# A change to a kernel

A Trainium2 kernel in raw Bass. Each change is traced through the code before it is run; then its result is given, and at the end why.

## The inputs

From the reference program:

~~~python
kernel_name = 'mk_decoder_preln_d2_seqx_r8_4beb38'
~~~

The reference program's inputs, by name, type and shape:

~~~text
x: float32 [4, 256, 256]
ctx_512: float32 [4, 1601, 64]
L0_attn_Wk: float32 [256, 256]
L0_attn_Wv: float32 [256, 256]
L0_attn_Wr: float32 [256, 256]
L0_attn_Wo: float32 [256, 256]
L0_attn_time_decay: float32 [16, 16]
L0_attn_time_first: float32 [16, 16]
L0_xattn_Wq: float32 [2048, 256]
L0_xattn_w_kc_q: float32 [16, 128, 192]
L0_xattn_w_kc_kv: float32 [16, 128, 64]
L0_xattn_W_qr: float32 [16, 192, 64]
L0_xattn_W_kr: float32 [16, 64, 64]
L0_xattn_Wo: float32 [256, 2048]
L0_ffn_gate_weight: float32 [8, 256]
L0_ffn_w1: float32 [8, 256, 256]
L0_ffn_w2: float32 [8, 256, 256]
L1_attn_w_qkv: float32 [3072, 256]
L1_attn_w_o: float32 [256, 2048]
L1_attn_qn_g: float32 [128]
L1_attn_qn_b: float32 [128]
L1_attn_kn_g: float32 [128]
L1_attn_kn_b: float32 [128]
L1_xattn_Wq: float32 [256, 256]
L1_xattn_Wkv_expand: float32 [512, 64]
L1_xattn_Wout: float32 [256, 256]
L1_ffn_router_w: float32 [16, 256]
L1_ffn_router_bias: float32 [16]
L1_ffn_Wu: float32 [16, 256, 128]
L1_ffn_Wg: float32 [16, 256, 128]
L1_ffn_Wd: float32 [16, 128, 256]
L1_ffn_Su: float32 [1, 256, 256]
L1_ffn_Sg: float32 [1, 256, 256]
L1_ffn_Sd: float32 [1, 256, 256]
~~~

## The kernel

This version passes the check below. Parts that the changes do not touch are left out, as marked.

~~~python
from contextlib import ExitStack
import numpy as np
import concourse.bass as bass
from concourse import mybir
P = 128
F32 = mybir.dt.float32
F32R = mybir.dt.float32r
BF16 = mybir.dt.bfloat16
U32 = mybir.dt.uint32
IndirectOffsetOnAxis = bass.IndirectOffsetOnAxis
ALU = mybir.AluOpType
ACT = mybir.ActivationFunctionType
AX = mybir.AxisListType.X
LN_EPS = 1e-5
B, T, C = 4, 256, 256
NT = B * T // P
KC = C // P
# ... lines 18 to 25 left out
E0, E1 = 8, 16
CAP0 = 160
SLOTS0 = E0 * CAP0
# ... lines 29 to 34 left out
class PsumBanks:
# ... lines 36 to 54 left out
    def filled(self, key):
        return self.filled_sem, self.jobs[key][0] + 1
    def emptied(self, key):
        by, n = self.jobs[key][1:3]
        return self.emptied_sem[by], n
    def take(self, key, by):
        self.taken[by] += 1
        assert self.jobs[key][1:3] == (by, self.taken[by]), (key, self.jobs[key], self.taken)
        return self.bank(key)
def decoder(nc, x, ctx_512, L0_attn_Wk, L0_attn_Wv, L0_attn_Wr, L0_attn_Wo, L0_attn_time_decay, L0_attn_time_first,
# ... lines 65 to 69 left out
    with ExitStack() as ctx:
# ... lines 71 to 73 left out
        def sem(name):
            return ctx.enter_context(nc.semaphore(name))
        X = sb("X", [P, NT, C])
# ... lines 77 to 84 left out
        def at(name, offset, shape, dt=F32):
            size = int(np.prod(shape[1:])) * 4
            assert offset + size <= room, (name, offset + size, room)
            return nc.alloc_sbuf_tensor_at(name, shape, dt, offset=arena + offset)
        HN_AT, HT_AT = at("HN", 168192, [P, NT, C]), at("HT", 176384, [P, KC, NT * P])
        HN_3, HT_3 = at("HN_3", 126976, [P, NT, C]), at("HT_3", 135168, [P, KC, NT * P])
        HN, HT = [HN_AT] * 6, [HT_AT] * 6
        HN[2], HT[2] = HN_3, HT_3
# ... lines 93 to 95 left out
        r_w = at("r_w", 0, [P, KC, B * T])
        r_wv = at("r_wv", 8192, [P, KC, B * T])
        r_sig = at("r_sig", 16384, [P, KC, B * T])
        r_num = at("r_num", 24576, [P, KC, B * T])
        r_den = at("r_den", 32768, [P, KC, B * T])
        r_decay = at("r_decay", 40960, [P, KC, B * T])
        r_ones = at("r_ones", 49152, [P, B * T])
# ... lines 103 to 105 left out
        KVR = at("KVR", 91168, [P, B, LT, D])
# ... lines 107 to 129 left out
        QALL = at("QALL", 0, [P, PAIRS, B, 2, T], F32R)
# ... lines 131 to 141 left out
        CTX = at("CTX", 151744, [P, PAIRS, B * T])
        CTXL = at("CTXL", 151744, [P, PAIRS, B * T], F32R)
        UL = at("UL", 184576, [P, PAIRS, C], F32R)
        g_nat = at("g_nat", 34816, [E0, C])
        g_T = at("g_T", 35840, [P, KC, E0])
        f_w1 = at("f_w1", 0, [P, E0, KC, C])
        f_w2 = at("f_w2", 16384, [P, E0, KC, C])
# ... lines 149 to 152 left out
        f_b = at("f_b", 40448, [P, NT, E1])
        f_v = at("f_v", 41472, [P, NT, E1])
        f_oh = at("f_oh", 42496, [P, NT, E1])
        f_oh2 = at("f_oh2", 43520, [P, NT, E1])
# ... lines 157 to 163 stand in the diff
        f_idx = at("f_idx", 46912, [P, NT], U32)
        f_xT = at("f_xT", 47104, [P, KC, SLOTS0])
        f_hT = at("f_hT", 57344, [P, 2, KC * CAP0])
        f_yg = at("f_yg", 159744, [P, NT, C])
        f_xg = at("f_xg", 168192, [P, SLOTS0 // P, C])
# ... lines 169 to 171 left out
        QKT = at("QKT", 0, [P, 20, B * T])
# ... lines 173 to 196 left out
        y_lat = at("y_lat", 159744, [P, B * 2, D])
# ... lines 198 to 202 left out
        y_latT = at("y_latT", 138240, [D, B, T])
        y_hm = at("y_hm", 142336, [P, 2])
        y_kr = at("y_kr", 86016, [P, KC, B * T])
        y_km = [at("y_km0", 94208, [P, 2, B * T]), at("y_km1", 18432, [P, 2, B * T])]
        y_q = at("y_q", 143360, [P, KC, B * T])
        PAD = 32
        y_v = at("y_v", 184576, [P, B, 2, H, PAD])
        y_ax = [at("y_ax0", 176384, [P, 2, B * T]), at("y_ax1", 151552, [P, 2, B * T])]
# ... lines 211 to 230 left out
        e_idx = at("e_idx", 53568, [P, 2 * NT], U32)
        e_qu = at("e_qu", 53632, [P, 2 * NT], U32)
# ... lines 233 to 238 left out
        e_ids = at("e_ids", 54144, [P, 32], U32)
        e_ef = at("e_ef", 54272, [P, 32])
        e_eid = at("e_eid", 54400, [P, 32], U32)
# ... lines 242 to 245 left out
        e_hs = at("e_hs", 102400, [P, 2, B * T])
# ... lines 247 to 254 left out
        xs1 = nc.dram_tensor("token_rows_6", [B * T, C], F32, kind="Internal").ap()
        ys1 = nc.dram_tensor("tile_results_6", [TILES1 * P, C], F32, kind="Internal").ap()
        filled = sem("bank_filled")
        emptied = {"act": sem("bank_emptied_by_act"), "dve": sem("bank_emptied_by_dve"),
                   "act_turned": sem("turned_bank_emptied_by_act"),
                   "dve_shared": sem("shared_bank_emptied_by_dve")}
        banks = PsumBanks(PS, filled, emptied)
# ... lines 262 to 272 left out
        moe0_loaded = sem("moe0_weights_loaded")
# ... lines 274 to 276 left out
        lat_loaded = sem("latent_weights_loaded")
        km_ready = sem("masked_keys_ready")
        v_cleared = sem("padded_values_cleared")
        wo_padded = sem("latent_output_weights_padded")
        moe1_loaded = sem("moe1_weights_loaded")
# ... lines 282 to 290 stand in the diff
        res_back = [sem(f"token_results_loaded_{t}") for t in range(NT)]
        router_loaded = sem("router_loaded")
        xs1_stored = sem("token_rows_stored")
        choice_ready = sem("two_choices_ready")
        onehot_ready = sem("slot_one_hots_ready")
# ... lines 296 to 309 left out
        hn_ready = sem("normalised_tiles")
# ... lines 311 to 365 left out
        UNITS = B * PAIRS
# ... lines 367 to 404 left out
        NEXT0 = [range(GROUP0[e] + 1 if e else 0, GROUP0[min(e + 1, E0 - 1)] + 1) for e in range(E0)]
# ... lines 406 to 417 left out
        def _(pe):
            def begin(key, by):
                ps = banks.claim(key, by)
                if banks.earlier(key) is not None:
                    pe.wait_ge(*banks.emptied(banks.earlier(key)))
                return ps
            def mm(o, a, b, start=True, stop=True, **kw):
                return nc.tensor.matmul(o, a, b, start=start, stop=stop, **kw)
            def turn(key, by, parts):
                ps = begin(key, by)
                c = 0
                for a in parts:
                    r, w = a.shape
                    last = nc.tensor.transpose(ps[0:w, c:c + r], a, ident[0:r, 0:r])
                    c += r
                last.then_inc(filled, 1)
            def turn_x(k, halves=range(2)):
                for g in halves:
                    pe.wait_ge(hn_ready, NT * k + 4 * (g + 1))
# ... lines 437 to 605 left out
            def turned_scores(u, blocks):
# ... lines 607 to 610 left out
                for lt in blocks:
# ... lines 612 to 614 left out
                    mm(ps, KL[b % 2][0:68, lt * P:lt * P + w], QM[u % 2][0:68, :], False, True).then_inc(st_full, 1)
            def context(u, blocks):
# ... lines 617 to 619 left out
                for lt in blocks:
# ... lines 621 to 623 left out
                    for h in range(2):
                        last = mm(CTX_BANK[h * D:(h + 1) * D, 0:T], KVR[0:w, b, lt, :],
                                  PW[c][0:w, j * HALF + h * T:j * HALF + (h + 1) * T], lt == 0, lt == LT - 1)
                    if j == 1 or lt == LT - 1:
                        last.then_inc(ctx_part, 1)
            def weight_sums(u):
                pe.wait_ge(acc_step, ADDS * (u + 1))
                ps = st_begin("sums", u)
                for h in range(2):
                    last = mm(ps[h * D:(h + 1) * D, 0:T], ones[:, 0:D], WS[u % 2][:, h * T:(h + 1) * T])
# ... lines 634 to 666 left out
            def attended(t):
# ... lines 668 to 677 left out
                ps = begin(("xo", t), "dve")
                split_product(ps[:, 0:C], [(context_high(b, p)[:, at_:at_ + P], CTXL[:, p, t * P:(t + 1) * P],
                                            weights_high(p), UL[:, p, :]) for p in range(PAIRS)]).then_inc(filled, 1)
            def turn_half(g):
                pe.wait_ge(hn_ready, NT * 2 + 4 * (g + 1))
                for kc in range(KC):
                    turn(("ht", 2, g, kc), "act" if g or kc else "dve",
                         [HN[2][:, 4 * g + i, kc * P:(kc + 1) * P] for i in range(4)])
            def logits0(g):
                for kc in range(KC):
                    pe.wait_ge(*banks.emptied(("ht", 2, g, kc)))
                ps = begin(("logits0", g), "dve")
                for i in range(4):
                    t = 4 * g + i
                    for kc in range(KC):
                        last = mm(ps[:, i * E0:(i + 1) * E0], HT[2][:, kc, t * P:(t + 1) * P], g_T[:, kc, :], kc == 0, kc == KC - 1)
                last.then_inc(filled, 1)
            def rank0():
                pe.wait_ge(mask_ready, NT - 1)
                ps = begin("rank0", "dve")
# ... lines 698 to 705 stand in the diff
                if e >= 1:
                    pe.wait_ge(*banks.emptied(("xg", GROUP0[e] - 1))) if GROUP0[e] else None
                if e == 0:
                    pe.wait_ge(experts_loaded, 32)
                ps = begin(("u0", e), "act")
                for it in range(KC):
                    for kc in range(KC):
                        last = mm(ps[:, it * CAP0:(it + 1) * CAP0], f_w1[:, e, kc, it * P:(it + 1) * P],
                                  f_xT[:, kc, e * CAP0:(e + 1) * CAP0], kc == 0, kc == KC - 1)
                last.then_inc(filled, 1)
            def down0(e):
                pe.wait_ge(*banks.emptied(("u0", e)))
                ps = begin(("d0", e), "dve")
                for i in range(2):
                    for it in range(KC):
                        o = it * CAP0 + i * CAP0 // 2
                        last = mm(ps[0:CAP0 // 2, i * C:(i + 1) * C], f_hT[:, e % 2, o:o + CAP0 // 2], f_w2[:, e, it, :],
                                  it == 0, it == KC - 1)
                last.then_inc(filled, 1)
            def qkv_weights(kc, groups=range(6)):
                pe.wait_ge(gqa_loaded, 32)
                for g in groups:
                    turn(("awT", kc, g), "act", [a_nat[:, 4 * g + i, kc * P:(kc + 1) * P] for i in range(4)])
            for t in range(2):
                attended(t)
            weight_sums(UNITS - 1)
            for t in range(2, 6):
# ... lines 733 to 739 stand in the diff
            pe.wait_ge(*banks.emptied(("gT", 1)))
            logits0(0)
            qkv_weights(0, range(0, 4))
            turn_half(1)
# ... lines 744 to 750 stand in the diff
                if e < E0:
                    for g in NEXT0[e]:
                        slots_turned(g)
                    up0(e)
# ... lines 755 to 758 left out
            def qkv(n):
                t, g = n // 6, n % 6
                ps = begin(("qkv", t, g), "dve" if g < 5 else "act")
                for kc in range(KC):
                    last = mm(ps, HT[3][:, kc, t * P:(t + 1) * P], a_wT[:, kc, g * HALF:(g + 1) * HALF], kc == 0, kc == 1)
                last.then_inc(filled, 1)
            def qk_turn(n):
                pe.wait_ge(qk_ready, n + 1)
                turn(("qkT", n), "act", [a_m1[:, n % 6, i * P:(i + 1) * P] for i in range(4)])
# ... lines 768 to 775 left out
            def softmax_units(tag, units, turnable, score, use):
                for k in range(len(units) + 4):
                    if k < len(units):
                        score(k, units[k])
                    if 3 <= k < len(units) + 3:
                        m = k - 3
                        pe.wait_ge(*turnable(m))
                        for kb in range(units[m][-1] + 1):
                            turn((tag, "pt", m, kb), "dve" if kb else "act_turned",
# ... lines 785 to 790 left out
            def mask(ps, st, heads):
                diagonal = ps[:, 0:heads * P * (st + 1)].rearrange("p (h k) -> p h k", h=heads)[:, :, st * P:(st + 1) * P]
                mm(diagonal, s_identb[:, :], s_maskb[:, :].unsqueeze(1).to_broadcast([P, heads, P]), True, False,
                   skip_group_check=True)
            def a_score(n, unit):
# ... lines 796 to 798 left out
                for i in range(st + 1):
                    ps = begin(("a", "s", n, i), "act")
                    heads = 4 // (st + 1)
                    mask(ps, st, heads)
                    for j in range(heads):
                        h = 4 * g + i * 2 + j
                        last = mm(ps[:, j * nk:(j + 1) * nk], QKT[:, h, tok], QKT[:, H + g, 2 * b * P:2 * b * P + nk], False,
                                  j == heads - 1, skip_group_check=True)
                    last.then_inc(filled, 1)
            def a_use(n, unit):
                b, g, st = unit
                ps = begin(("a", "o", n), "dve")
                for kb in range(st + 1):
                    last = mm(ps, a_v[:, 2 * b + kb, g * P:(g + 1) * P], s_pt[:, n % 2, kb, :], kb == 0, kb == st)
                last.then_inc(filled, 1)
            def latents():
                pe.wait_ge(lat_loaded, 16 * (4 + B))
                turn("ykvT", "act", [y_wkv[:, i, :] for i in range(4)])
                for g in range(2):
                    turn(("ylat", g), "act", [y_lat[:, 4 * g + i, :] for i in range(4)])
                turn("ywqT", "act", [y_wq[:, ot, kc * P:(kc + 1) * P] for kc in range(KC) for ot in range(KC)])
                for ct in range(KC):
                    for g in range(2):
                        pe.wait_ge(*banks.emptied(("ylat", g)))
                        ps = begin(("yk", ct, g), "act")
                        mm(ps, y_kvT[:, ct * P:(ct + 1) * P], y_latT[:, 2 * g:2 * g + 2, :]).then_inc(filled, 1)
                for b in range(B):
# ... lines 826 to 895 left out
            def rank1():
# ... lines 897 to 900 left out
                mm(ps[:, P:2 * P], ones[:, :], both).then_inc(filled, 1)
# ... lines 902 to 921 left out
            def tile_down(j):
                pe.wait_ge(*banks.emptied(("eh", j)))
                ps = begin(("ey", j), "act")
                mm(ps[:, 0:C], e_hT[:, j % 2, :], m_wd[:, bass.ds(of_tile[j], 1), :]).then_inc(filled, 1)
# ... lines 926 to 958 left out
        def _(act):
            steps = [0]
            def link(ins):
                steps[0] += 1
                ins.then_inc(act_step, 1)
                act.wait_ge(act_step, steps[0])
            def copy_out(key, dst, src=None):
                ps = banks.take(key, "act")
                act.wait_ge(*banks.filled(key))
                nc.scalar.activation(dst, src(ps) if src else ps, ACT.Copy).then_inc(emptied["act"], 1)
# ... lines 969 to 1076 left out
            def context_out(u):
                b, p = divmod(u, PAIRS)
                act.wait_ge(ctx_part, CHUNKS * (u + 1))
                nc.scalar.activation(CTX[:, p, b * T:(b + 1) * T], CTX_BANK[:, 0:T], ACT.Copy).then_inc(ctx_read, 1)
            def high_part(u):
                b, p = divmod(u, PAIRS)
                act.wait_ge(norm_done, u + 1)
                nc.scalar.activation(context_high(b, p), CTX[:, p, b * T:(b + 1) * T], ACT.Copy).then_inc(ch_ready, 1)
# ... lines 1085 to 1100 left out
            copy_out(("gT", 0), g_T[:, 0, :], lambda ps: ps[:, 0:E0])
            copy_out(("gT", 1), g_T[:, 1, :], lambda ps: ps[:, 0:E0])
            deviations(2, 1)
            for g in range(4):
                copy_out(("awT", 0, g), a_wT[:, 0, g * HALF:(g + 1) * HALF])
            for kc in range(KC):
                heads_out(2, 1, kc)
            for g in range(4, 6):
                copy_out(("awT", 0, g), a_wT[:, 0, g * HALF:(g + 1) * HALF])
            act.wait_ge(e_shift, 1)
            nc.scalar.activation(f_e[:, :, 0:E0], f_b[:, :, 0:E0], ACT.Exp).then_inc(e_exp, 1)
            for g in range(6):
                copy_out(("awT", 1, g), a_wT[:, 1, g * HALF:(g + 1) * HALF])
            for g in range(8):
# ... lines 1115 to 1122 stand in the diff
                    act.wait_ge(*banks.filled(("d0", e - 2)))
                nc.scalar.activation(f_hT[:, e % 2, :], ps[:, 0:KC * CAP0], ACT.Gelu).then_inc(emptied["act"], 1)
            for g in range(2):
                deviations(3, g)
            ht_out(3)
            ended(act, 3)
            def qk_out(n):
                t, g = n // 5, n % 5
                copy_out(("qkT", n), QKT[:, 4 * g:4 * g + 4, t * P:(t + 1) * P])
# ... lines 1132 to 1138 left out
            for n in range(5 * NT + 4):
# ... lines 1140 to 1151 left out
                if n % 5 == 0 and n >= 5 and n <= 5 * NT:
                    copy_out(("qkv", n // 5 - 1, 5), a_v[:, n // 5 - 1, :])
# ... lines 1154 to 1156 left out
            def softmax_units(tag, units, base_n, scale):
                for k in range(len(units) + 3):
                    if k >= 3:
# ... lines 1160 to 1163 left out
                        ps = banks.take(key, "act_turned")
                        act.wait_ge(*banks.filled(key))
                        nc.scalar.activation(s_pt[:, m % 2, 0, :], ps, ACT.Copy).then_inc(emptied["act_turned"], 1)
                    if k < len(units):
# ... lines 1168 to 1173 left out
                        for i in range(4 // per):
                            ps = banks.take((tag, "s", k, i), "act")
# ... lines 1176 to 1183 left out
            copy_out("ykvT", y_kvT[:, :], lambda ps: ps[0:D, :])
            for g in range(2):
                copy_out(("ylat", g), y_latT[:, 2 * g:2 * g + 2, :], lambda ps: ps[0:D, :])
            copy_out("ywqT", y_wqT[:, :, :])
            for ct in range(KC):
                for g in range(2):
                    copy_out(("yk", ct, g), y_kr[:, ct, g * HALF:(g + 1) * HALF])
            act.wait_ge(v_cleared, 1)
            for b in range(B):
                copy_out(("yv", b), y_v[:, b, :, :, 0:16], lambda ps: ps.rearrange("p (k h d) -> p k h d", k=2, h=H))
# ... lines 1194 to 1235 left out
        def _(dve):
            steps = [0]
            def link(ins):
                steps[0] += 1
                ins.then_inc(dve_step, 1)
                dve.wait_ge(dve_step, steps[0])
            V = nc.vector
            def copy_out(key, dst, src=None):
                ps = banks.take(key, "dve")
                dve.wait_ge(*banks.filled(key))
                V.tensor_copy(dst, src(ps) if src else ps).then_inc(emptied["dve"], 1)
            def normalise(k, g, before=None):
# ... lines 1248 to 1260 left out
                for t in tiles:
                    V.tensor_scalar(HN[k][:, t, :], X[:, t, :], mv[:, t, 0:1], rstd[:, t:t + 1],
                                    ALU.subtract, ALU.mult).then_inc(hn_ready, 1)
# ... lines 1264 to 1266 left out
            def added(tag):
                def add(t):
# ... lines 1269 to 1275 left out
            def residual(key, t):
                ps = banks.take(key, "dve")
                dve.wait_ge(*banks.filled(key))
                V.tensor_tensor(X[:, t, :], X[:, t, :], ps[:, 0:C], ALU.add).then_inc(emptied["dve"], 1)
# ... lines 1280 to 1289 left out
            for ct in range(KC):
# ... lines 1291 to 1300 left out
                V.tensor_tensor_scan(r_num[:, ct, :], r_decay[:, ct, :], r_wv[:, ct, :], 0.0, ALU.mult, ALU.add).then_inc(scan_step, 1)
                V.tensor_tensor_scan(r_den[:, ct, :], r_decay[:, ct, :], r_w[:, ct, :], 0.0, ALU.mult, ALU.add).then_inc(scan_step, 1)
# ... lines 1303 to 1309 left out
            for g in range(2):
                for kc in range(KC):
# ... lines 1312 to 1314 left out
                    V.tensor_tensor(z_HTl[:, g, kc, :], ps, z_HTh[:, g, kc, :].bitcast(F32), ALU.subtract).then_inc(emptied["dve"], 1)
# ... lines 1316 to 1340 left out
            for n in range(2 * PAIRS):
                if n + 1 < 2 * PAIRS:
                    rotate(n + 1)
                if n == 2 * PAIRS - 2:
                    for q in range(4):
# ... lines 1346 to 1349 left out
                        V.tensor_tensor(KL[0][0:D, cols], ps[0:D, 0:w], KH[0][0:D, cols].bitcast(F32),
                                        ALU.subtract).then_inc(emptied["dve"], 1)
                if n < 2 * PAIRS - 1:
                    lows(n)
            def keys(b, q):
# ... lines 1355 to 1357 left out
                V.tensor_tensor(KL[b % 2][0:D, cols], st_bank("keys", b, q)[0:D, 0:w], KH[b % 2][0:D, cols].bitcast(F32),
                                ALU.subtract).then_inc(kl_ready, 1)
            def maxima(n):
# ... lines 1361 to 1365 left out
                V.tensor_reduce(pm[u % 2][:, :, i // 3, i % 3], src, AX, ALU.max).then_inc(nat_read, 1)
            def tail_maxima(u):
# ... lines 1368 to 1371 left out
                V.tensor_reduce(pm[u % 2][:, :, :, 3], src, AX, ALU.max).then_inc(tail_read, 1)
            def all_maxima(u):
# ... lines 1374 to 1377 left out
                V.tensor_reduce(nm[u % 2][:, :].rearrange("p (h s) -> p h s", h=2), pm[u % 2][:, :, :, :], AX, ALU.max,
                                negate=True).then_inc(mx_ready, 1)
            def maximum_rows(u):
# ... lines 1381 to 1383 left out
                V.tensor_tensor(QM[u % 2][64:68, :].rearrange("p (j t) -> p j t", j=4),
                                st_bank("maxima", u)[0:4, 0:P].unsqueeze(1).to_broadcast([4, 4, P]),
                                ident[0:4, 0:4].unsqueeze(2).to_broadcast([4, 4, P]), ALU.mult).then_inc(qm_ready, 1)
            def normalised(u):
                b, p = divmod(u, PAIRS)
                dve.wait_ge(sum_full, u + 1)
                sums = st_bank("sums", u)[:, 0:T]
# ... lines 1391 to 1393 left out
                out_ = CTX[:, p, b * T:(b + 1) * T]
                V.tensor_tensor(out_, out_, sums, ALU.mult).then_inc(norm_done, 1)
            def low_part(u):
                b, p = divmod(u, PAIRS)
                dve.wait_ge(ch_ready, u + 1)
                V.tensor_tensor(CTXL[:, p, b * T:(b + 1) * T], CTX[:, p, b * T:(b + 1) * T], context_high(b, p).bitcast(F32),
                                ALU.subtract).then_inc(cl_ready, 1)
            def weights_low_part(p):
                dve.wait_ge(uh_ready, p + 1)
                V.tensor_tensor(UL[:, p, :], U[:, p, :], weights_high(p).bitcast(F32), ALU.subtract).then_inc(ul_ready, 1)
# ... lines 1404 to 1435 left out
            def attended(t):
# ... lines 1437 to 1439 left out
                if t == 6:
                    copy_out(("ht", 2, 0, 0), HT[2][:, 0, 0:HALF])
# ... lines 1442 to 1444 left out
            def bcast(a, n):
                return a.unsqueeze(2).to_broadcast([P, a.shape[1], n])
            def first_choice(tiles, E, src, dst, m):
                v = f_v[:, tiles, 0:E]
                link(V.tensor_reduce(f_mx[:, m, tiles], src[:, tiles, 0:E], AX, ALU.max))
                link(V.tensor_tensor(v, src[:, tiles, 0:E], bcast(f_mx[:, m, tiles], E), ALU.is_equal))
# ... lines 1451 to 1457 stand in the diff
                copy_out(("logits0", g), f_l[:, tiles, 0:E0], lambda ps: ps[:, 0:4 * E0].rearrange("p (t e) -> p t e", t=4))
                dve.wait_ge(*banks.emptied(("logits0", g)))
                first_choice(tiles, E0, f_l, f_oh, 0)
                for t in range(1, 5) if g == 0 else range(5, NT):
                    dve.wait_ge(mask_ready, t - 1) if t > 1 else None
                    V.tensor_tensor(f_pre[:, t, 0:E0], f_pre[:, t - 1, 0:E0], f_oh[:, t - 1, 0:E0], ALU.add).then_inc(mask_ready, 1)
            V.tensor_tensor(f_b[:, :, 0:E0], f_l[:, :, 0:E0], bcast(f_mx[:, 0, :], E0), ALU.subtract).then_inc(e_shift, 1)
            ps = banks.take("rank0", "dve")
            rank = ps[:, 0:NT * E0].rearrange("p (t e) -> p t e", t=NT)
            dve.wait_ge(*banks.filled("rank0"))
            link(V.tensor_scalar(f_v[:, :, 0:E0], rank, float(CAP0), float(1 << 16), ALU.is_ge, ALU.mult))
            dve.wait_ge(slots_cleared, 1)
            V.tensor_tensor(f_v[:, :, 0:E0], f_v[:, :, 0:E0], rank, ALU.add).then_inc(emptied["dve"], 1)
            dve.wait_ge(*banks.emptied("rank0"))
            link(V.tensor_tensor(f_v[:, :, 0:E0], f_v[:, :, 0:E0], f_base[:, :].unsqueeze(1).to_broadcast([P, NT, E0]), ALU.add))
# ... lines 1473 to 1478 stand in the diff
            def weigh(key, n, e):
                ps = banks.take(key, "dve")
                dve.wait_ge(*banks.filled(key))
                if n >= 2:
                    dve.wait_ge(*banks.emptied((key[0], n - 2, key[2])))
                for tt in range(2):
                    t = 4 * (n % 2) + 2 * key[2] + tt
                    ins = V.scalar_tensor_tensor(X[:, t, :], ps[:, tt * C:(tt + 1) * C], f_comb[:, t, e:e + 1], X[:, t, :],
                                                 ALU.mult, ALU.add)
                ins.then_inc(emptied["dve"], 1)
            def centre(kc):
                for g in range(5):
                    dve.wait_ge(*banks.emptied(("awT", kc, g)))
                for h in (0, 10):
                    qk = a_wT[:, kc, h * P:(h + 10) * P].rearrange("p (h d) -> p h d", d=P)
                    mu = a_mu[:, kc, h:h + 10]
                    link(V.tensor_reduce(mu, qk, AX, ALU.add))
                    link(V.tensor_scalar(mu, mu, 1.0 / P, None, ALU.mult))
                    link(V.tensor_tensor(qk, qk, mu.unsqueeze(2).to_broadcast([P, 10, P]), ALU.subtract))
                    yield
            def result(t):
                dve.wait_ge(res_back[t], 16)
                V.scalar_tensor_tensor(X[:, t, :], f_yg[:, t, :], f_mx[:, 2, t:t + 1], X[:, t, :],
                                       ALU.mult, ALU.add).then_inc(res_added, 1)
                dve.wait_ge(res_added, t + 1)
            for kc in range(KC):
# ... lines 1505 to 1513 stand in the diff
                    if e >= 4:
                        dve.wait_ge(res_sent[(e - 1) % 3], 16 * ((e - 1) // 3))
                    V.tensor_copy(f_y[:, (e - 1) % 3, :], ps[0:CAP0 // 2, :]).then_inc(emptied["dve"], 1)
            normalise(3, 0, result)
# ... lines 1518 to 1520 left out
            def table(a):
                return a.unsqueeze(1).to_broadcast([P, 4, a.shape[1]])
            def m1_of(n):
                return a_m1[:, n % 6, :].rearrange("p (h d) -> p h d", h=4)
            def parts(n):
                i, s = n % 5 // 4, n // 5 % 2
                key = ("qkv", n // 5, n % 5)
                ps = banks.take(key, "dve")
# ... lines 1529 to 1538 left out
                V.tensor_reduce(a_ss[:, n % 4, :], a_sq[:, n % 2, :].rearrange("p (h d) -> p h d", h=4), AX,
                                ALU.add).then_inc(emptied["dve"], 1)
# ... lines 1541 to 1551 left out
            def softmax_units(tag, units, base_n, scale, after):
                for k in range(len(units) + 4):
                    if k < len(units):
                        per, nk = heads_in_bank(tag, units[k]), P * (units[k][-1] + 1)
                        for i in range(4 // per):
                            key = (tag, "s", k, i)
                            dve.wait_ge(*banks.filled(key))
                            ins = V.tensor_reduce(s_mx[:, k % 3, i * per:(i + 1) * per],
                                                  banks.bank(key)[:, 0:per * nk].rearrange("p (h k) -> p h k", h=per), AX, ALU.max)
# ... lines 1561 to 1566 left out
                    if 3 <= k < len(units) + 3 and units[k - 3][-1]:
# ... lines 1568 to 1570 left out
                        copy_out((tag, "pt", m, 1), s_pt[:, m % 2, 1, :])
                    if k >= 4:
                        after(k - 4, units[k - 4])
            def a_after(n, unit):
                b, g, st = unit
                copy_out(("a", "o", n), QKT[:, 4 * g:4 * g + 4, (2 * b + st) * P:(2 * b + st + 1) * P])
# ... lines 1577 to 1579 left out
            def y_after(n, unit):
                b, ct, hg, st = unit
                copy_out(("y", "o", n), y_ax[ct][:, hg, (2 * b + st) * P:(2 * b + st + 1) * P], lambda ps: ps[:, 0:P])
# ... lines 1583 to 1585 left out
            copy_out(("ht", 5, 1, 0), HT[5][:, 0, HALF:2 * HALF])
# ... lines 1587 to 1603 left out
            V.tensor_tensor(e_any[:, :, :].rearrange("p e t -> p t e"), e_oh[:, 0, :, :], e_oh[:, 1, :, :], ALU.add).then_inc(choice_ready, 1)
# ... lines 1605 to 1607 left out
            for half in range(2):
                V.tensor_tensor(half_of(f_e, half), logits[half], bcast(half_of(f_mx[:, 0, :], half), E1),
                                ALU.subtract).then_inc(emptied["dve_shared"], 1)
# ... lines 1611 to 1615 left out
            V.tensor_tensor(flat(e_rank), flat(e_incl), ps[:, 0:P], ALU.add).then_inc(emptied["dve"], 1)
# ... lines 1617 to 1634 left out
            for k in range(2):
                V.tensor_tensor(e_B[:, NT * k:NT * (k + 1), :], bcast(e_q[:, NT * k:NT * (k + 1)], P),
                                e_iota.unsqueeze(1).to_broadcast([P, NT, P]), ALU.is_equal).then_inc(onehot_ready, 1)
# ... lines 1638 to 1643 left out
            V.tensor_reduce(e_idf[:, :], ps[:, 0:64].rearrange("p (s j) -> p j s", s=2), AX, ALU.add).then_inc(emptied["dve"], 1)
# ... lines 1645 to 1673 left out
            for t in range(NT):
                dve.wait_ge(*banks.emptied(("sd", t)))
                dve.wait_ge(both_back[t], 32)
                V.scalar_tensor_tensor(X[:, t, :], e_yg[:, t, 0, :], e_w[:, 0, t:t + 1], X[:, t, :], ALU.mult, ALU.add).then_inc(both_added, 1)
                dve.wait_ge(both_added, t + 1)
                V.scalar_tensor_tensor(X[:, t, :], e_yg[:, t, 1, :], e_w[:, 1, t:t + 1], X[:, t, :], ALU.mult, ALU.add).then_inc(x_final, 1)
            ended(dve, 6)
        @block.gpsimd
        def _(pool):
            G = nc.gpsimd
            steps = [0]
            def link(ins):
                steps[0] += 1
                ins.then_inc(pool_step, 1)
                pool.wait_ge(pool_step, steps[0])
# ... lines 1689 to 1705 left out
            def split(p):
# ... lines 1707 to 1712 left out
                for i in range(2):
                    ins = G.tensor_tensor(low[i], parts[i], high[i].bitcast(F32), ALU.subtract)
# ... lines 1715 to 1718 left out
            def roped(b):
# ... lines 1720 to 1723 left out
                link(G.tensor_tensor(r, kt1[:, :, :], kt2[:, :, :], ALU.add))
# ... lines 1725 to 1727 left out
            pool.wait_ge(kv_loaded, 16 * (2 * B + 2))
# ... lines 1729 to 1745 left out
            def added_up(u):
                for i in range(5):
# ... lines 1748 to 1752 left out
                    G.tensor_tensor(ACC[:, :], PW[0][:, :] if i == 0 else ACC[:, :], PW[i + 1][:, :], ALU.add).then_inc(acc_step, 1)
# ... lines 1754 to 1756 left out
                G.tensor_tensor(WS[u % 2][:, :], ACC[:, 0:HALF], ACC[:, HALF:2 * HALF], ALU.add).then_inc(acc_step, 1)
                pool.wait_ge(acc_step, ADDS * u + 6)
                pool.wait_ge(p_ready, LT * (u + 1))
                G.tensor_tensor(WS[u % 2][0:LREST, :], WS[u % 2][0:LREST, :], PW[6][0:LREST, :], ALU.add).then_inc(acc_step, 1)
            for u in range(UNITS):
                b, p = divmod(u, PAIRS)
                n = (u + 1) // PAIRS + 1 if u else 1
                if (u == 0 or p == PAIRS - 1) and n < B:
# ... lines 1765 to 1769 left out
            def head_tables(i, s):
# ... lines 1771 to 1775 left out
                link(G.tensor_tensor(a_bt[:, i, s, :], a_cos[:, s, :], bias, ALU.mult))
                link(G.tensor_tensor(a_tmp[:, s, 0:64], a_sin[:, s, 0:64], bias[:, 64:128], ALU.mult))
                link(G.tensor_tensor(a_tmp[:, s, 64:128], a_sin[:, s, 64:128], bias[:, 0:64], ALU.mult))
                link(G.tensor_tensor(a_bt[:, i, s, :], a_bt[:, i, s, :], a_tmp[:, s, :], ALU.add))
# ... lines 1780 to 1794 stand in the diff
                pool.wait_ge(res_sent[i], 16 * len(range(i, E0, 3)))
            for t in range(NT):
                G.indirect_dma_start(f_yg[:, t, :], None, ys0, IndirectOffsetOnAxis(ap=f_idx[:, t:t + 1], axis=0),
                                     bounds_check=last_slot, oob_is_err=False).then_inc(res_back[t], 16)
            ended(pool, 3)
            def rotated(n):
                pool.wait_ge(m_part, n + 1)
                G.tensor_tensor(a_m1[:, n % 6, :], a_m1[:, n % 6, :], a_m2[:, n % 2, :], ALU.add).then_inc(m_sum, 1)
            def biased(n):
# ... lines 1804 to 1806 left out
                G.tensor_tensor(m1, m1, a_bt[:, i, s, :].unsqueeze(1).to_broadcast([P, 4, P]), ALU.add).then_inc(qk_ready, 1)
# ... lines 1808 to 1829 left out
            pool.wait_ge(lat_loaded, 16 * (4 + B))
# ... lines 1831 to 1840 left out
            for j in range(TILES1):
                if j >= 8:
                    pool.wait_ge(*banks.filled(("ex", j - 8)))
                G.indirect_dma_start(e_x[:, j % 8, :], None, xs1, IndirectOffsetOnAxis(ap=e_ids[:, j:j + 1], axis=0)).then_inc(tile_back[j % 8], 16)
            for i in range(4):
                pool.wait_ge(tile_sent[i], 16 * len(range(i, TILES1, 4)))
            for t in range(NT):
                for k in range(2):
                    G.indirect_dma_start(e_yg[:, t, k, :], None, ys1, IndirectOffsetOnAxis(ap=e_idx[:, k * NT + t:k * NT + t + 1], axis=0)).then_inc(both_back[t], 16)
            ended(pool, 6)
        @block.sync
        def _(sp):
# ... lines 1853 to 1881 left out
            for b in range(B):
# ... lines 1883 to 1895 left out
            for u in range(UNITS):
# ... lines 1897 to 1899 left out
                for h in range(2):
                    sp.dma_start(QM[u % 2][0:D, h * T:(h + 1) * T].bitcast(F32),
                                 QALL[h * D:(h + 1) * D, p, b, h, :].bitcast(F32)).then_inc(qh_moved[u % 2], 16)
            sp.wait_ge(phase_ended, 4 * 2)
# ... lines 1904 to 1924 stand in the diff
                             f_y[:, e % 3, :].rearrange("p (i c) -> p i c", i=2)).then_inc(res_sent[e % 3], 16)
            sp.wait_ge(phase_ended, 4 * 3)
            sp.dma_start(s_mask[:, :], mask_c).then_inc(masks_loaded, 16)
            sp.wait_ge(*banks.filled(("a", "o", len(A_UNITS) - 1)))
# ... lines 1929 to 1931 left out
            for b in range(B):
                sp.dma_start(y_lat[:, 2 * b:2 * b + 2, :], ctx_512[b, 0:T, :].rearrange("(t p) d -> p t d", p=P)).then_inc(lat_loaded, 16)
# ... lines 1934 to 1946 left out
            sp.dma_start(e_c[:, 0:473], tri_c[:, P:P + 473]).then_inc(moe1_loaded, 16)
# ... lines 1948 to 1954 left out
            for g in range(2):
                sp.wait_ge(hn_ready, NT * 5 + 4 * (g + 1))
                sp.dma_start(xs1[4 * g * P:4 * (g + 1) * P, :].rearrange("(t p) c -> p t c", p=P),
                             HN[5][:, 4 * g:4 * (g + 1), :]).then_inc(xs1_stored, 16)
# ... lines 1959 to 1965 left out
def shape_constants():
# ... lines 1967 to 1971 left out
    a = np.repeat(angles(T, QW, 10000.0), 2, axis=-1)
    cos, sin = np.cos(a), np.sin(a)
    half = QW // 2
    other = np.concatenate([sin[:, half:], -sin[:, :half]], axis=-1)
    pair = lambda t: np.tile(np.concatenate([t.T[i] for i in (slice(0, P), slice(0, P), slice(P, QW), slice(P, QW))])
                             .reshape(3, P, T).transpose(1, 0, 2), (1, 1, 2))
    c["cosq_c"], c["sinq_c"] = pair(cos), pair(other)
    a = np.zeros((LT * P, D), f)
    a[:L] = np.repeat(angles(L, D, 10000.0), 2, axis=-1)
# ... lines 1981 to 1987 left out
    c["tri_c"] = np.concatenate([
        tri, row(np.arange(P)), row(P * np.arange(32)), row(np.arange(32)), np.arange(P, dtype=f)[:, None],
        row(P * np.tile(np.arange(NT), 2)), row(P * np.arange(8)), row(np.tile(np.arange(NT) > 0, E1)), tri - 1], axis=1)
    a = angles(T, P, 1000000.0)
# ... lines 1992 to 2024 left out
~~~

## The check

Each version is built for the chip and then run in the instruction-level simulator with its race detector on. The run must end, and the outputs must be finite and agree with the reference within bounds. A version can fail by a data race, a semaphore race, a deadlock, NaN or inf, wrong values, a read of memory that it has not written, or a refusal by the build. The simulator fills memory that was never written with NaN and refuses most reads of bytes that still belong to an earlier tile.

## Change 1, to the kernel above

~~~diff
--- before.py
+++ after.py
@@ -157,7 +157,18 @@
         f_pre = at("f_pre", 44544, [P, NT, E1])
         f_mx = at("f_mx", 45568, [P, 4, NT])
         f_comb = at("f_comb", 45824, [P, NT, E1X])
-        xs0 = nc.dram_tensor("slot_rows_3", [SLOTS0, C], F32, kind="Internal").ap()
+        xs0 = nc.dram_tensor("token_rows_3", [B * T, C], F32, kind="Internal").ap()
+        TILES0 = SLOTS0 // P
+        f_c = at("f_c", 32768, [P, 512])
+        f_iota, f_tiles, f_p, f_high = f_c[:, 0:P], f_c[:, 128:128 + TILES0], f_c[:, 192:193], f_c[:, 193:193 + NT]
+        f_B = at("f_B", 190720, [P, NT, P], BF16)
+        f_A = at("f_A", 57344, [P, NT, 2, TILES0], BF16)
+        f_one = at("f_one", 58368, [P, NT, TILES0], BF16)
+        f_qu = at("f_qu", 59392, [P, NT], U32)
+        f_q = at("f_q", 59424, [P, NT])
+        f_jq = at("f_jq", 59456, [P, NT])
+        f_idf = at("f_idf", 59488, [P, TILES0])
+        f_ids = at("f_ids", 59552, [P, TILES0], U32)
         ys0 = nc.dram_tensor("slot_results_3", [SLOTS0, C], F32, kind="Internal").ap()
         f_base = at("f_base", 46848, [P, E0])
         f_slot = at("f_slot", 46880, [P, NT])
@@ -282,9 +293,10 @@
         x_high1 = sem("normalised_high_parts_2")
         w1_split = sem("folded_query_weights_split")
         slots_cleared = sem("slot_rows_cleared")
-        slots_zeroed = sem("slot_rows_zeroed")
         slots_ready = sem("token_slots_ready")
-        rows_sent = sem("token_rows_sent")
+        slot_onehot = sem("first_slot_one_hots_ready")
+        slot_ids = sem("slot_tokens_ready")
+        rows_sent = sem("token_rows_stored_3")
         res_added = sem("token_results_added")
         rows_back = [sem(f"slot_rows_loaded_{g}") for g in range(SLOTS0 // P // 2)]
         res_sent = [sem(f"slot_results_sent_{i}") for i in range(3)]
@@ -698,8 +710,8 @@
                 mm(ps[:, 0:NT * E0], f_tri[:, :], f_oh[:, :, 0:E0], True, False)
                 mm(ps[:, 0:NT * E0], ones[:, :], f_pre[:, :, 0:E0], False, True).then_inc(filled, 1)
             def slots_turned(g):
-                pe.wait_ge(rows_back[g], 16)
-                turn(("xg", g), "dve" if g % 2 else "act",
+                pe.wait_ge(rows_back[g], 32)
+                turn(("xg", g), "act",
                      [f_xg[:, j, kc * P:(kc + 1) * P] for kc in range(KC) for j in (2 * g, 2 * g + 1)])
             def up0(e):
                 pe.wait_ge(*banks.emptied(("xg", GROUP0[e])))
@@ -733,7 +745,7 @@
                 attended(t)
             turn_half(0)
             attended(6)
-            pe.wait_ge(moe0_loaded, 16 * 3)
+            pe.wait_ge(moe0_loaded, 16 * 4)
             turn(("gT", 0), "act", [g_nat[:, 0:P]])
             turn(("gT", 1), "act", [g_nat[:, P:C]])
             attended(7)
@@ -744,7 +756,13 @@
             logits0(1)
             qkv_weights(0, range(4, 6))
             rank0()
-            qkv_weights(1)
+            qkv_weights(1, range(0, 4))
+            pe.wait_ge(slot_onehot, 1)
+            ps = begin("ids0", "dve")
+            for t in range(NT):
+                last = mm(ps[:, 0:2 * TILES0], f_B[:, t, :], f_A[:, t, :, :].rearrange("p s j -> p (s j)"), t == 0, t == NT - 1)
+            last.then_inc(filled, 1)
+            qkv_weights(1, range(4, 6))
             for g in range(8):
                 turn(("awo", g), "act", [a_wo[:, ot, h * P:(h + 1) * P] for h in (2 * g, 2 * g + 1) for ot in range(KC)])
             for e in range(E0 + 1):
@@ -1115,8 +1133,7 @@
                 copy_out(("awo", g), a_woT[:, 2 * g:2 * g + 2, :])
             for e in range(E0):
                 for g in NEXT0[e]:
-                    if g % 2 == 0:
-                        copy_out(("xg", g), f_xT[:, :, 2 * g * P:2 * (g + 1) * P], lambda ps: ps.rearrange("p (k s) -> p k s", k=KC))
+                    copy_out(("xg", g), f_xT[:, :, 2 * g * P:2 * (g + 1) * P], lambda ps: ps.rearrange("p (k s) -> p k s", k=KC))
                 ps = banks.take(("u0", e), "act")
                 act.wait_ge(*banks.filled(("u0", e)))
                 if e >= 2:
@@ -1451,7 +1468,7 @@
                 link(V.tensor_tensor(v, v, f_rev[:, tiles, 0:E], ALU.mult))
                 link(V.tensor_reduce(f_mx[:, 3, tiles], v, AX, ALU.max))
                 link(V.tensor_tensor(dst[:, tiles, 0:E], v, bcast(f_mx[:, 3, tiles], E), ALU.is_equal))
-            dve.wait_ge(moe0_loaded, 16 * 3)
+            dve.wait_ge(moe0_loaded, 16 * 4)
             link(V.memset(f_pre[:, 0, :], 0.0))
             for g in range(2):
                 tiles = slice(4 * g, 4 * g + 4)
@@ -1473,6 +1490,20 @@
             link(V.tensor_tensor(f_v[:, :, 0:E0], f_v[:, :, 0:E0], f_oh[:, :, 0:E0], ALU.mult))
             link(V.tensor_reduce(f_slot[:, :], f_v[:, :, 0:E0], AX, ALU.add))
             V.tensor_copy(f_idx[:, :], f_slot[:, :]).then_inc(slots_ready, 1)
+            dve.wait_ge(slots_ready, 1)
+            link(V.tensor_scalar(f_qu[:, :], f_idx[:, :], P - 1, None, ALU.bitwise_and))
+            link(V.tensor_copy(f_q[:, :], f_qu[:, :]))
+            link(V.tensor_tensor(f_jq[:, :], f_slot[:, :], f_q[:, :], ALU.subtract))
+            link(V.tensor_tensor(f_one[:, :, :], bcast(f_jq[:, :], TILES0), f_tiles.unsqueeze(1).to_broadcast([P, NT, TILES0]), ALU.is_equal))
+            V.tensor_scalar(f_A[:, :, 0, :], f_one[:, :, :], f_p, None, ALU.mult)
+            V.tensor_tensor(f_A[:, :, 1, :], f_one[:, :, :], bcast(f_high, TILES0), ALU.mult)
+            V.tensor_tensor(f_B[:, :, :], bcast(f_q[:, :], P), f_iota.unsqueeze(1).to_broadcast([P, NT, P]),
+                            ALU.is_equal).then_inc(slot_onehot, 1)
+            ps = banks.take("ids0", "dve")
+            dve.wait_ge(*banks.filled("ids0"))
+            V.tensor_reduce(f_idf[:, :], ps[:, 0:2 * TILES0].rearrange("p (s j) -> p j s", s=2), AX, ALU.add).then_inc(emptied["dve"], 1)
+            dve.wait_ge(*banks.emptied("ids0"))
+            V.tensor_copy(f_ids[:, :], f_idf[:, :]).then_inc(slot_ids, 1)
             dve.wait_ge(e_exp, 1)
             link(V.tensor_reduce(f_mx[:, 1, :], f_e[:, :, 0:E0], AX, ALU.add))
             link(V.reciprocal(f_mx[:, 2, :], f_mx[:, 1, :]))
@@ -1505,9 +1536,6 @@
                 for _ in centre(kc):
                     pass
             for e in range(E0 + 1):
-                for g in NEXT0[e] if e < E0 else ():
-                    if g % 2:
-                        copy_out(("xg", g), f_xT[:, :, 2 * g * P:2 * (g + 1) * P], lambda ps: ps.rearrange("p (k s) -> p k s", k=KC))
                 if e >= 1:
                     ps = banks.take(("d0", e - 1), "dve")
                     dve.wait_ge(*banks.filled(("d0", e - 1)))
@@ -1780,15 +1808,13 @@
                 pool.drain().then_inc(tables_ready, 1)
             for e in range(E0):
                 G.memset(f_base[:, e:e + 1], float(e * CAP0))
-            G.memset(f_xg[:, :, :], 0.0)
             pool.drain().then_inc(slots_cleared, 1)
             link(G.memset(f_yg[:, :, :], 0.0))
             last_slot = G.to_reg(SLOTS0 - 1)
-            pool.wait_ge(slots_zeroed, 16)
-            pool.wait_ge(slots_ready, 1)
-            for t in range(NT):
-                G.indirect_dma_start(xs0, IndirectOffsetOnAxis(ap=f_idx[:, t:t + 1], axis=0), HN[2][:, t, :], None,
-                                     bounds_check=last_slot, oob_is_err=False).then_inc(rows_sent, 16)
+            pool.wait_ge(rows_sent, 32)
+            pool.wait_ge(slot_ids, 1)
+            for j in range(TILES0):
+                G.indirect_dma_start(f_xg[:, j, :], None, xs0, IndirectOffsetOnAxis(ap=f_ids[:, j:j + 1], axis=0)).then_inc(rows_back[j // 2], 16)
             for n in range(4):
                 head_tables(n // 2, n % 2)
             for i in range(3):
@@ -1904,21 +1930,22 @@
             sp.dma_start(g_nat[:, :], L0_ffn_gate_weight).then_inc(moe0_loaded, 16)
             sp.dma_start(f_rev[:, :, :], rev_c).then_inc(moe0_loaded, 16)
             sp.dma_start(f_tri[:, :], tri_c[:, 0:P]).then_inc(moe0_loaded, 16)
+            sp.dma_start(f_c[:, 0:209], tri_c[:, P:P + 209]).then_inc(moe0_loaded, 16)
             sp.dma_start(a_nat[:, :, :], L1_attn_w_qkv.rearrange("(o p) c -> p o c", p=P)).then_inc(gqa_loaded, 16)
             sp.dma_start(a_wo[:, :, :], L1_attn_w_o.rearrange("(o p) k -> p o k", p=P)).then_inc(gqa_loaded, 16)
+            def rows_stored(g):
+                sp.wait_ge(hn_ready, NT * 2 + 4 * (g + 1))
+                sp.dma_start(xs0[4 * g * P:4 * (g + 1) * P, :].rearrange("(t p) c -> p t c", p=P),
+                             HN[2][:, 4 * g:4 * (g + 1), :]).then_inc(rows_sent, 16)
+            rows_stored(0)
             sp.wait_ge(*banks.emptied(("xo", NT - 1)))
+            rows_stored(1)
             sp.dma_start(a_cos[:, :, :], cos1_c).then_inc(gqa_bcast, 16)
             sp.dma_start(a_sin[:, :, :], sin1_c).then_inc(gqa_bcast, 16)
             for i, a in enumerate((L1_attn_qn_g, L1_attn_qn_b, L1_attn_kn_g, L1_attn_kn_b)):
                 sp.dma_start(a_gb[:, i, :], a.partition_broadcast(P)).then_inc(gqa_bcast, 16)
-            sp.wait_ge(slots_cleared, 1)
-            sp.dma_start(xs0.rearrange("(j p) c -> p j c", p=P), f_xg[:, :, :]).then_inc(slots_zeroed, 16)
             sp.dma_start(f_w1[:, :, :, :], L0_ffn_w1.rearrange("e (k p) i -> p e k i", p=P)).then_inc(experts_loaded, 16)
             sp.dma_start(f_w2[:, :, :, :], L0_ffn_w2.rearrange("e (k p) i -> p e k i", p=P)).then_inc(experts_loaded, 16)
-            sp.wait_ge(rows_sent, 16 * NT)
-            for g in range(SLOTS0 // P // 2):
-                sp.dma_start(f_xg[:, 2 * g:2 * g + 2, :],
-                             xs0[2 * g * P:2 * (g + 1) * P, :].rearrange("(j p) c -> p j c", p=P)).then_inc(rows_back[g], 16)
             for e in range(E0):
                 sp.wait_ge(*banks.emptied(("d0", e)))
                 sp.dma_start(ys0[e * CAP0:(e + 1) * CAP0, :].rearrange("(i p) c -> p i c", i=2),
~~~

### Trace

1. Hunks in order.
- Allocation: xs0 becomes [1024, 256] token rows. New SBUF views are f_c, f_B, f_A, f_one, f_qu, f_q, f_jq, f_idf, f_ids.
- Semaphores: slots_zeroed goes; slot_onehot and slot_ids come; rows_sent is reused.
- PE: slots_turned waits 32 and always hands the bank to "act"; moe0_loaded becomes 64; an "ids0" bank is inserted among the awT turns.
- ACT: copies every xg group.
- DVE: one-hots, ids0 reduce and f_ids added; odd xg copies removed.
- Pool: f_xg memset and scatter removed; ten gathers added.
- SP: f_c load and two row stores added; zeroing store and slot loads removed.

2. Constants. tri_c after its first 128 columns holds arange(128), P*arange(32), arange(32), one column of p, then P*tile(arange(8), 2). In f_c these are 0:128, 128:160, 160:192, 192 and 193:209. f_tiles = 128:138, f_p = 192 and f_high = 193:201 match. The load `f_c[:, 0:209]` covers every read. Four moe0_loaded DMAs give 64, and both waiters ask for 64, the full count.

3. Does the arithmetic give token numbers? For slot 300, q = 300 & 127 = 44 and f_jq = 256, which equals f_tiles[2]. An overflowing token has 65536 added, so no tile matches and it contributes zero. f_A holds p up to 127 and 128*t up to 896, both exact in bf16; f_B is 0 or 1. The matmul over eight t gives [q, (s j)], the reduce adds s=0 and s=1, and the id is 128t+p. An empty slot gets id 0, a valid finite row whose result no token fetches. Values are sound, and the gather ids lie in 0..1023.

4. Are operands legal? `ps[:, 0:20]` is one bank, written fp32 from two bf16 operands. The DVE reduce has one PSUM input and an fp32 SBUF output. The bitwise op reads and writes U32. Chained DVE steps use link or waits; f_A and f_B are different bytes, and slot_onehot rides on the last DVE op of a strict FIFO queue. Nothing is refused by what is printed.

5. Bank bookkeeping. `take` asserts per-engine order. PE claims for DVE: logits0, rank0, ids0, then d0; DVE takes rank0, ids0, d0. PE claims for ACT: awT(1,0..3), awT(1,4..5), awo, then per expert xg and u0; ACT takes the same order. No assertion fires on these.

6. Can it block? PE waits slot_onehot after awT(1,3). DVE reaches it after rank0, which PE issued earlier, and after slots_cleared, which Pool drains without waiting for the new semaphores. Pool then waits rows_sent 32: SP's rows_stored(0) needs hn_ready 20 and rows_stored(1) needs 24, both from DVE's normalise(2, g). slot_ids follows ids0. No cycle is visible.

7. DRAM order. The xs0 stores end with rows_sent = 32, both in full, and Pool waits for exactly that before a gather. Each rows_back[g] receives j = 2g and 2g+1, hence 32, and PE waits 32. That count needs both full completions, so it is sound.

8. Space. f_w1 ends at 16384, f_w2 at 32768; f_c takes 32768 to 34816, where g_nat starts. f_B starts at 190720 and even at four bytes per element ends at 194816, under y_v's 200960. Earlier users of f_c's bytes and some of f_B's are in omitted lines, so their lifetimes cannot be closed here.

9. The block at 57344. f_xT is 2*1280*4 = 10240 bytes from 47104, ending at 57344. f_hT is 2*320*4 = 2560 bytes, 57344 to 59904. Its half 0 is 57344 to 58624, its half 1 is 58624 to 59904. f_A and f_one (58368 to 58528) sit under half 0. f_qu, f_q, f_jq, f_idf and f_ids (59552 to 59592) sit under half 1. Who orders the overwrites?

10. Half 0: Gelu(0) comes after u0(0), which PE issues after the ids0 matmuls read f_A, and which needs rows_back, hence slot_ids, hence all DVE reads of f_one. Closed.

11. Half 1: `nc.scalar.activation(f_hT[:, e % 2, :], ...)` at e = 1 overwrites f_ids. The readers are ten Pool gathers with `ap=f_ids[:, j:j + 1]`. With CAP0 = 160 and groups of 256 slots, expert 0 ends in group 0, expert 1 (slots to 319) in group 1, expert 2 (to 479) in group 1. GROUP0 itself is defined in omitted lines, but f_xT coverage requires at least this. `NEXT0[0]` = range(0, 2), `NEXT0[1]` = range(2, 2), `NEXT0[2]` = range(2, 3).

12. So PE at e = 0 waits rows_back[0] and rows_back[1], both 32, meaning gathers j = 0..3. At e = 1 it turns no group and runs up0(1). ACT copies xg 0 and 1, runs Gelu(0), then waits only filled(u0,1); the d0 wait beside it is under `if e >= 2`. Gelu(1) then writes 58624 to 59904.

13. Could something else order gathers j = 4..9 first? experts_loaded comes from SP, whose loads do not wait on Pool's gathers. up0(1) waits emptied of xg 1. rows_back[2..4] are first awaited at e = 2, 3 and 5. Pool issue order puts j = 4 after j = 3 but gives ACT no completion of j = 4. The Trainium skill's DMA page says queue or engine placement orders nothing between DMAs and only the completion semaphore does. Thus f_ids[:, 4..9] is read with no edge to Gelu(1)'s write. A late gather would take Gelu bit patterns as row numbers.

14. Other new neighbours: f_xg loses its memset, but all ten columns are gathered before a turn reads them. f_idx and f_slot lie below f_xT and stay intact for the result gathers. HN[2] is read by SP's stores, and rows_sent closes those before Pool's gathers.

15. Weighing. Indexing, counts, bank order and progress hold. The fault found is the unordered write of f_hT half 1 over f_ids while gathers 4 to 9 may still read it. The missing edge exists on every schedule, though the gathers may usually be early in time, which leaves some doubt about its being reported. The forecast is a data race, met before wrong values would be compared.

Verdict before the run: it fails with a data race (chance of passing: 33 in 100).

### Result

The version read memory that it had not written, or went out of bounds.

~~~text
RuntimeError: Attempt to read data for sbuf tensor f_ids_149 (id: 113) accessed memory that's potentially conflicting with
  - f_hT_154 (line 88, 
~~~

## Trying a fix

Steps 11 to 13 found this fault. The message, cut after "line 88," in its first entry, names their pair: the read of `f_ids_149` (id 113) and `f_hT_154`, whose half 1 covers it. ACT needs every gather's completion before Gelu(1); a wait there assumes no free bytes among left-out tensors.

~~~diff
--- before.py
+++ after.py
@@ -1139,4 +1139,7 @@
                 if e >= 2:
                     act.wait_ge(*banks.filled(("d0", e - 2)))
+                if e == 1:
+                    for g in range(TILES0 // 2):
+                        act.wait_ge(rows_back[g], 32)
                 nc.scalar.activation(f_hT[:, e % 2, :], ps[:, 0:KC * CAP0], ACT.Gelu).then_inc(emptied["act"], 1)
             for g in range(2):
~~~

Each of the five `rows_back` semaphores reaches 32 only when both of its gathers are complete, so all ten reads of `f_ids` precede the first write to half 1. The gathers wait for `rows_sent` and `slot_ids`, neither of which needs Gelu(1), so no cycle arises. The steps on counts and values hold. The remaining risk is another lifetime overlap, in left-out lines, that this early stop hid. Chance of passing: 80 in 100.

The patched version passed the check.

The run confirms that waits on `rows_back` before Gelu(1) satisfy the check; the patched version was not run on a chip. They cure the fault. The waits on `rows_back[0]` and `rows_back[1]` likely repeat order that PE already gave. Gelu(1) can no longer overlap gathers 4 to 9. The other place to mend is the address of `f_ids`: 46944 to 47104 holds none of the printed `f_` tensors, though tensors on left-out lines might use it.

## Why change 1 failed

The deciding rule is the Trainium skill's DMA page: the full completion count shows that a DMA is done, and here neither the gathers' queue nor their place in the issue order shows it to ACT. Before the change no gather filled `f_xg`, and the scatter took its row numbers from `f_idx`, which lies below `f_xT` and outside `f_hT`. A chip is exposed too: a late gather could take Gelu bits as row numbers (not run).

The trace in hindsight. Steps 9 to 13 reached the named pair and the missing order. What went wrong is in step 15: "The forecast is a data race, met before wrong values would be compared." It never weighed the check's own sentence that the simulator "refuses most reads of bytes that still belong to an earlier tile". Two names from `at(...)` over the same bytes, one written by ACT before the other's reader has run, is a case for that refusal. The step also kept a 33 percent chance because the gathers "may usually be early"; yet step 12 had shown that only four of ten need be complete.

Step 8 places the earlier users of `f_c`'s bytes in omitted lines. One of them is printed: `r_den` starts at 32768 and covers all of `f_c`, and `sp.wait_ge(phase_ended, 4 * 2)` stands before the load of `f_c`.

To carry over. When a change places an index table in an arena that a later buffer reuses, count how many of its gathers the first overwriting instruction really waits for. Where two named tensors share the bytes, weigh the simulator's ownership refusal as well as its race detector.
